# A change to a kernel

A Trainium2 kernel in raw Bass. Each change is traced through the code before it is run; then its result is given, and at the end why.

## The kernel

This version passes the check below. Parts that the changes do not touch are left out, as marked.

~~~python
from contextlib import ExitStack
import numpy as np
import concourse.bass as bass
from concourse import mybir
F32 = mybir.dt.float32
F16 = mybir.dt.float16
I32 = mybir.dt.int32
ALU = mybir.AluOpType
ACT = mybir.ActivationFunctionType
AX = mybir.AxisListType
P = 128
N_NODES = 3125
D = 256
KD = D // P
# ... lines 15 to 17 left out
NP = NT * P
LAST = N_NODES - (NT - 1) * P
REL_ROW = -(-LAST // 32) * 32
EROWS = 80
ECOLS = N_EDGES // EROWS
BLOCK = 125
KB = ECOLS // BLOCK
# ... lines 25 to 29 left out
BANKS = 3
# ... lines 31 to 39 left out
KH = HID // P
LAYERS = 3
# ... lines 42 to 49 left out
BANK = 512
# ... lines 51 to 76 left out
def at_start(k):
    return isinstance(k, int) and k == 0
def tile_loop(engine, step, n=2, ahead=0, behind=0):
    first = max(1, -(-behind // n))
    whole = (NT - ahead) // n
# ... lines 82 to 92 left out
def rows(t):
    return bass.ds(t * P, P)
def used_rows(t, whole=False):
# ... lines 96 to 104 left out
def build_counts(nc, ins, cst, dr):
    with ExitStack() as ctx:
        sb = lambda n, s, d=F32: ctx.enter_context(nc.sbuf_tensor(n, s, d))
        sem = cst.semaphores.stage("graph_")
        pb = lambda n: ctx.enter_context(nc.psum_tensor(n, [P, BANK], F32))
# ... lines 110 to 125 left out
        first = sb("first", [EROWS, KB])
# ... lines 127 to 142 left out
        ps = [pb(f"ps_counts{i}") for i in range(2 * BANKS)]
# ... lines 144 to 148 left out
        beyond_ready, counted, block_ready, begin_ready = (sem("beyond_ready"), sem("counted"), sem("block_ready"),
                                                           sem("begin_ready"))
# ... lines 151 to 172 left out
        with nc.Block() as block:
            @block.sync
            def _(sp):
# ... lines 176 to 186 left out
                sp.dma_start(dr.x0[N_NODES:NP, :], zeros[0:NP - N_NODES, :]).then_inc(filled, 16)
                sp.wait_ge(filled, 16 * 2)
            @block.gpsimd
            def _(pool):
# ... lines 191 to 230 left out
                nc.gpsimd.memset(cst.counts[:, :, STEPS * WSTEP * WIN:NP], 0.0).then_inc(padded, 1)
            @block.vector
            def _(dve):
# ... lines 234 to 398 left out
                dve.sem_inc(slow_finished, 1)
# ... lines 400 to 408 left out
            def _(pe):
                pe.sem_inc(bank_done, BANKS * 2)
# ... lines 411 to 478 left out
            def _(act):
                act.dma_start(raw[:, 2], ins["edge_type_16"].rearrange("(p e) -> p e", p=EROWS)).then_inc(edge_loaded, 16)
                nc.scalar.preload_act_table(ACT.Copy)
                act.sem_inc(moved, BANKS * 2)
                def step(it, b):
                    for a in range(BANKS):
                        act.wait_ge(bank_done, (it + 2) * BANKS + a + 1)
                        nc.scalar.copy(cst.counts[:, :, bass.ds((it * BANKS + a) * SUB * WIN, SUB * WIN)].rearrange("p s (j n) -> p s j n", j=SUB),
                                       ps[b * BANKS + a][:, 0:SUB * PLACES].rearrange("p (j s n) -> p s j n", j=SUB, n=WIN)).then_inc(moved, 1)
# ... lines 488 to 505 left out
def load_layer(sp, ins, cst, layer):
    for k in range(KD):
        sp.dma_start(cst.layer_weights[:, k, 0:D], ins["L0_gnn_W_self"][layer, rows(k), :]).then_inc(cst.layer_loaded, 16)
        sp.dma_start(cst.layer_weights[:, k, D:2 * D], ins["L0_gnn_W_neigh"][layer, rows(k), :]).then_inc(cst.layer_loaded, 16)
    sp.dma_start(cst.layer_bias, ins["L0_gnn_bias"][layer].partition_broadcast(P)).then_inc(cst.layer_loaded, 16)
def project(nc, ins, cst, dr, layer, source, parts, room, stages, earlier, source_stored):
    norm = layer == 0
    sem = cst.semaphores.stage(f"proj{layer}_")
    weights, bias, w_loaded = cst.layer_weights, cst.layer_bias, cst.layer_loaded
    w_count = 16 * LAYER_LOADS * (layer + 1)
    B = 4
# ... lines 517 to 521 left out
    stored = [sem(f"stored{b}") for b in range(2)]
# ... lines 523 to 530 left out
    def load(sp, t, b, use):
        if source_stored is not None:
            sp.wait_ge(source_stored[b % 2], use * 32 + (b // 2 + 1) * 16)
        sp.dma_start(h[b], source[rows(t), :]).then_inc(h_loaded[b], 16)
    def sync(sp):
        def step(k, b):
            t = k * B + b
            if not past(t + B):
                sp.wait_ge(normed if norm else turned, t + 1)
                if source_stored is not None:
                    sp.sem_inc(row_free, 1)
                load(sp, t + B, b, k + 1)
            sp.wait_ge(own_ready, t + 1)
            sp.dma_start(dr.own[rows(t), :], own[b % 2][:]).then_inc(stored[b % 2], 16)
# ... lines 545 to 597 left out
    def vector(dve):
# ... lines 599 to 604 left out
        def step(k, buf):
# ... lines 606 to 617 left out
            if not early(t - 2):
                dve.wait_ge(stored[b], (k * 2 + buf // 2) * 16)
            nc.vector.tensor_tensor(own[b][:], ps_o[b][:, 0:D], bias, ALU.add).then_inc(own_ready, 1)
        dve.wait_ge(w_loaded, w_count)
        if earlier is not None:
            dve.wait_ge(earlier.lo_ready, NT)
            for b in range(2):
                dve.wait_ge(earlier.stored[b], 16 * uses(b))
# ... lines 626 to 642 left out
    stages.own_ready, stages.lo_ready, stages.stored = own_ready, lo_ready, stored
    return stages
def aggregate(nc, ins, cst, dr, tag, parts, target, room, stages, mine, earlier, following=None, relu=False, residual=None,
              mixture=None, next_layer=None):
    sem = cst.semaphores.stage(tag)
    own, total, out, ps = room.own_in, room.total, room.out, room.ps
    loaded = [sem(f"loaded{b}") for b in range(2)]
    stored = [sem(f"stored{b}") for b in range(2)]
    summed, taken, ready = sem("summed"), sem("taken"), sem("ready")
    if mixture is not None:
        E, router, router_bias, gamma, beta, logit = mixture
        before, inner, xn, xT, stats = room.before, room.inner, room.xn, room.xT, room.stats
        weights, bias, scale, shift = room.router, room.bias, room.scale, room.shift
# ... lines 656 to 663 left out
    def sync(sp):
        def load(t, b):
            sp.dma_start(own[b], dr.own[rows(t), :]).then_inc(loaded[b], 16)
            if residual is not None:
                sp.dma_start(before[b], residual[rows(t), :]).then_inc(loaded[b], 16)
        def store_tokens(u, b):
            sp.wait_ge(normed, u + 1)
            sp.dma_start(dr.tokens[rows(u), :], xn[b][:]).then_inc(tokens_stored[b], 16)
        def step(k, b):
# ... lines 673 to 676 left out
            sp.dma_start(target[rows(t), :], out[b][:]).then_inc(stored[b], 16)
# ... lines 678 to 681 left out
        for b in range(2):
            sp.wait_ge(mine.stored[b], 16)
# ... lines 684 to 686 left out
        if mixture is not None:
            sp.dma_start(weights[:], router.rearrange("(k p) e -> p k e", p=P)).then_inc(w_loaded, 16)
            for to, row in ((bias[:], router_bias), (scale, gamma), (shift, beta)):
                sp.dma_start(to, row.partition_broadcast(P)).then_inc(w_loaded, 16)
        for b in range(2):
            sp.wait_ge(mine.stored[b], 16 * uses(b))
        loop(sp, step)
        if mixture is not None:
            store_tokens(NT - 1, (NT - 1) % 2)
            for b in range(2):
                sp.wait_ge(stored[b], 16 * uses(b))
# ... lines 698 to 754 left out
    def vector(dve):
        def token(u, b, stores):
# ... lines 757 to 765 left out
            nc.vector.tensor_tensor(xn[b][:], inner[b][:], shift, ALU.add).then_inc(normed, 1)
        def keep_logit(u, b):
            dve.wait_ge(scored, u + 1)
            nc.vector.tensor_tensor(tile_of(logit, u), ps_l[b][:, 0:E], bias[:], ALU.add).then_inc(logit_ready, 1)
        def step(k, b):
            t = k * 2 + b
            dve.wait_ge(summed, t + 1)
            if not at_start(k):
                dve.wait_ge(stored[b], k * 16)
# ... lines 775 to 801 left out
        if earlier is not None:
            for b in range(2):
                dve.wait_ge(earlier.stored[b], 16 * uses(b))
        if mixture is not None:
            for b in range(2):
                dve.wait_ge(mine.stored[b], 16 * uses(b))
            dve.sem_inc(logit_ready, 2)
# ... lines 809 to 814 left out
    stages.taken, stages.stored = taken, stored
    return stages
def run_layers(nc, ins, cst, dr, parts, mixture):
    sources, targets = (dr.x0, dr.h1, dr.h2), (dr.h1, dr.h2, dr.x1)
    with ExitStack() as ctx:
        sb = lambda n, s, d=F32: ctx.enter_context(nc.sbuf_tensor("layer_" + n, s, d))
# ... lines 821 to 824 left out
        room.own_in, room.total, room.out = [a[:] for a in pair("own_in", [P, D])], pair("total", [P, D]), pair("out", [P, D])
        room.hn = [a[:] for a in room.total]
        room.before, room.scale, room.shift = cst.layer_rows[0:2], cst.layer_rows[2], cst.layer_rows[3]
        room.inner, room.xn, room.xT = room.rest, room.own, room.hT
        E, odd = mixture[0], cst.layer_rows[4]
        room.stats = [[odd[:, (i * 2 + b) * 10:(i * 2 + b + 1) * 10] for b in range(2)] for i in range(2)]
        room.router, room.bias = odd[:, 40:40 + KD * E].rearrange("p (k e) -> p k e", k=KD), odd[:, 40 + KD * E:40 + (KD + 1) * E]
        room.ps_t, room.ps_n, room.ps_o = bank("ps_t", [P, KD, P]), bank("ps_n", [P, BANK]), bank("ps_o", [P, BANK])
        room.ps = bank("ps", [P, 2 * D])
        projects, sums = [Stages() for _ in range(LAYERS)], [Stages() for _ in range(LAYERS)]
        for layer in range(LAYERS):
            first, last = layer == 0, layer == LAYERS - 1
# ... lines 837 to 869 left out
def tile_ends(nc, engine, plan, experts):
    _, ends = nc.values_load_multi_w_load_instructions(plan.bounds[0:1, experts, 1:2].rearrange("p e c -> p (e c)"),
                                                       engines=[engine.engine], min_val=1, max_val=plan.most)
    return ends
def route(nc, cst, dr, tag, E, logit, plan, expert_weights):
    with ExitStack() as ctx:
        sb = lambda n, s, d=F32: ctx.enter_context(nc.sbuf_tensor(tag + n, s, d))
        sem = cst.semaphores.stage(tag)
        pb = lambda n, s: ctx.enter_context(nc.psum_tensor(tag + n, s, F32))
# ... lines 879 to 886 left out
        chosen = sb("chosen", [P, 2, NT, E])
# ... lines 888 to 892 left out
        ends = sb("ends", [P, E])
# ... lines 894 to 908 left out
        consts, numbered = sem("consts"), sem("numbered")
# ... lines 910 to 912 left out
        with nc.Block(no_gpsimd_drain=True) as block:
# ... lines 914 to 943 left out
            def _(dve):
                dve.wait_ge(consts, 1)
                wide = lambda a: a.unsqueeze(2).to_broadcast([P, NT, E])
                for c in range(2):
# ... lines 948 to 955 left out
                    nc.vector.tensor_tensor(chosen[:, c], key[:], wide(least[:]), ALU.is_equal)
                    dve.drain()
                    if c == 0:
                        nc.vector.scalar_tensor_tensor(logit[:], chosen[:, c], -3e38, logit[:], ALU.mult, ALU.add)
                        dve.drain()
                nc.vector.tensor_tensor(either[:], chosen[:, 0], chosen[:, 1], ALU.add).then_inc(picked, 1)
# ... lines 962 to 973 left out
                dve.drain()
                nc.vector.tensor_tensor_scan(ends[:], ones[:], tiles[:], 0.0, ALU.mult, ALU.add)
                dve.drain()
# ... lines 977 to 982 stand in the diff
                dve.drain()
                nc.vector.scalar_tensor_tensor(upto[:], base[:].unsqueeze(2).to_broadcast([P, E, NT]), float(P), upto[:],
                                               ALU.mult, ALU.add)
# ... lines 986 to 990 left out
                for c in range(2):
                    nc.vector.tensor_tensor(chosen[:, c], slot[:], chosen[:, c], ALU.mult)
                dve.drain()
                nc.vector.tensor_reduce(slot_f[:], chosen[:], AX.X, ALU.add)
# ... lines 995 to 1014 left out
                nc.vector.reciprocal(plan.weight[0][:], least[:])
                dve.drain()
                nc.vector.tensor_tensor(plan.weight[1][:], plan.weight[0][:], ratio[:], ALU.mult)
# ... lines 1018 to 1022 left out
                nc.vector.tensor_scalar(second, ps_token[1][:, 0:MT], 0.0, float(NP), ALU.not_equal, ALU.mult)
# ... lines 1024 to 1034 left out
            def _(pool):
# ... lines 1036 to 1043 left out
                iota(spare_row[:], [[0, 1]], 1, 2 * NP - HALF)
                iota(number[:], [[1, P], [0, NT]], 0).then_inc(numbered, 1)
                pool.wait_ge(token_ready, 1)
                for b in range(2):
                    pool.indirect_dma_start(expert_weights.fetched[:, b, :], None, dr.tokens, bass.IndirectOffsetOnAxis(
                        ap=plan.token[:, b:b + 1], axis=0)).then_inc(expert_weights.fetch_done[b], 16)
def open_experts(ctx, nc, cst, tag, experts, w1, w2, b1, buffers, shelf=()):
    weights = Weights()
    sb = lambda n, s: ctx.enter_context(nc.sbuf_tensor(tag + n, s, F32))
    sem = cst.semaphores.stage(tag)
    homes = list(shelf) + [sb(f"rows{b}", [P, KH * D])[:] for b in range(2 * buffers - len(shelf))]
    weights.up = [homes[2 * b].rearrange("p (k h) -> p k h", k=KD) for b in range(buffers)]
    weights.down = [homes[2 * b + 1].rearrange("p (k d) -> p k d", k=KH) for b in range(buffers)]
    weights.b1, weights.b1_rows, weights.b1_loaded = b1, sb("b1_rows", [experts * KH, P]), sem("b1_loaded")
    weights.fetched, weights.fetch_done = sb("fetched", [P, 2, D]), [sem(f"fetch_done{b}") for b in range(2)]
# ... lines 1059 to 1061 left out
def load_expert(sp, weights, e, b):
    sp.dma_start(weights.up[b], weights.w1[bass.ds(e, 1)].rearrange("a (k p) h -> p (a k) h", p=P)).then_inc(
        weights.loaded[b], 16)
    sp.dma_start(weights.down[b], weights.w2[bass.ds(e, 1)].rearrange("a (k p) d -> p (a k) d", p=P)).then_inc(
        weights.loaded[b], 16)
def run_experts(nc, cst, dr, tag, weights, b2, function, plan):
    with ExitStack() as ctx:
        sb = lambda n, s, d=F32: ctx.enter_context(nc.sbuf_tensor(tag + n, s, d))
        sem = cst.semaphores.stage(tag)
        pb = lambda n, s: ctx.enter_context(nc.psum_tensor(tag + n, s, F32))
        E, B = weights.experts, weights.buffers
        up, down, w_loaded = weights.up, weights.down, weights.loaded
# ... lines 1074 to 1076 left out
        fetched, fetch_done = weights.fetched, weights.fetch_done
        x, x_ready = sb("x", [P, D]), sem("x_ready")
        index_ready, fetch_begun, fetch_ready = sem("index_ready"), sem("fetch_begun"), sem("fetch_ready")
        index, row = (sb(n, [P, 2], I32) for n in ("index", "row"))
# ... lines 1081 to 1083 left out
        ps_x, ps_y, ps_b = pb("ps_x", [P, KD, P]), pb("ps_y", [P, BANK]), pb("ps_b", [P, BANK])
        ps_h = [pb(f"ps_h{c}", [P, BANK]) for c in range(KH)]
        b1_turned, b2_loaded = sem("b1_turned"), sem("b2_loaded")
        x_turned, xT_ready = sem("x_turned"), sem("xT_ready")
        h_ready, hT_ready, y_product, y_ready = sem("h_ready"), sem("hT_ready"), sem("y_product"), sem("y_ready")
        y_stored, y_free = sem("y_stored"), sem("y_free")
        row_ready, store_begun = sem("row_ready"), sem("store_begun")
        most = max_tiles(E)
        def expert_loop(step, ends):
            for e in range(E):
                step(e, e // B, e % B, ends[e - 1] if e > 0 else 0, ends[e])
        with nc.Block(no_gpsimd_drain=True) as block:
            @block.sync
            def _(sp):
                sp.dma_start(b2_all[:], b2.partition_broadcast(P)).then_inc(b2_loaded, 16)
                for e in range(E - B):
                    sp.wait_ge(y_ready, plan.ends_sp[e] + 1)
# ... lines 1101 to 1107 stand in the diff
                    pool.sem_inc(fetch_ready, 1)
                    pool.wait_ge(index_ready, k * 2 + (b + 1))
                    pool.wait_ge(x_ready, k * 2 + (b + 1))
# ... lines 1111 to 1123 stand in the diff
                for b in range(2):
# ... lines 1125 to 1140 stand in the diff
                nc.tensor.transpose(ps_b[:, 0:E * KH], b1_rows[:], cst.ident[0:E * KH, 0:E * KH]).then_inc(b1_turned, 1)
                def turn(q):
                    pe.wait_ge(x_ready, q + 1)
# ... lines 1144 to 1147 left out
                def step(e, k, b, start, end):
                    with pe.Fori(start, end) as q:
# ... lines 1150 to 1157 left out
                        pe.wait_ge(y_ready, q + 1)
# ... lines 1159 to 1166 left out
            def _(act):
# ... lines 1168 to 1171 left out
                def step(e, k, b, start, end):
                    with act.Fori(start, end) as q:
                        for c in range(KH):
                            act.wait_ge(h_ready, q * KH + (c + 1))
                            nc.scalar.activation(hT[:, c, :], ps_h[c][:, 0:P], function,
                                                 bias=b1_col[:, bass.ds(e * KH + c, 1)]).then_inc(hT_ready, 1)
                        act.wait_ge(fetch_ready, q + 3)
                        act.wait_ge(x_turned, q + 2)
                        nc.scalar.copy(x[:], fetched[:, bass.ds(q % 2, 1), :].rearrange("p a d -> p (a d)")).then_inc(
                            x_ready, 1)
                expert_loop(step, plan.ends_act)
            @block.vector
            def _(dve):
                dve.sem_inc(y_ready, 1)
                nc.vector.tensor_copy(index[:], plan.token[:, 2:4]).then_inc(index_ready, 2)
                dve.wait_ge(fetch_ready, 1)
                nc.vector.tensor_copy(x[:], fetched[:, 0, :]).then_inc(x_ready, 1)
                dve.wait_ge(x_turned, 1)
                nc.vector.tensor_copy(xT[:], ps_x[:]).then_inc(xT_ready, 1)
                dve.wait_ge(fetch_ready, 2)
                nc.vector.tensor_copy(x[:], fetched[:, 1, :]).then_inc(x_ready, 1)
                dve.wait_ge(b2_loaded, 16)
                def step(e, k, b, start, end):
                    with dve.Fori(start, end) as q:
                        dve.wait_ge(x_turned, q + 2)
                        nc.vector.tensor_copy(xT[:], ps_x[:]).then_inc(xT_ready, 1)
                        dve.wait_ge(fetch_ready, q + 3)
                        nc.vector.tensor_copy(index[:, bass.ds(q % 2, 1)], plan.token[:, bass.ds(q + 4, 1)]).then_inc(index_ready, 1)
                        dve.wait_ge(y_product, q + 1)
                        dve.wait_ge(y_free, q + 1)
                        nc.vector.tensor_copy(row[:, bass.ds(q % 2, 1)], plan.row[:, bass.ds(q, 1)]).then_inc(row_ready, 1)
                        nc.vector.tensor_tensor(y[:, bass.ds(q % 2, 1), :].rearrange("p a d -> p (a d)"), ps_y[:, 0:D],
                                                b2_all[:, bass.ds(e, 1), :].rearrange("p a d -> p (a d)"),
                                                ALU.add).then_inc(y_ready, 1)
                end = 0
# ... lines 1207 to 1219 stand in the diff
    with ExitStack() as ctx:
        tag = "relate_"
        sb = lambda n, s, d=F32: ctx.enter_context(nc.sbuf_tensor(tag + n, s, d))
# ... lines 1223 to 1229 stand in the diff
        vectors = sb("vectors", [P, D])
        ps = [ctx.enter_context(nc.psum_tensor(tag + f"ps{b}", [P, 2 * D], F32)) for b in range(HEAD)]
        got = [sem(f"got{b}") for b in range(B)]
        stored, hn_stored, red_stored = ([sem(f"{n}{b}") for b in range(2)] for n in ("stored", "hn_stored", "red_stored"))
# ... lines 1234 to 1236 left out
        v_loaded, cleared, v_hi_ready, v_rest_ready, rels_ready = (sem("v_loaded"), sem("cleared"), sem("v_hi_ready"),
# ... lines 1238 to 1241 left out
        def sums_loop(engine, step):
            for t in range(HEAD + 2):
                step(t, t // 2, t % 2, t if t < HEAD else t % 2)
            with engine.Fori(HEAD // 2 + 1, NT // 2) as k:
                for b in range(2):
                    step(k * 2 + b, k, b, b)
            step(NT - 1, NT // 2, 0, 0)
        with nc.Block() as block:
            @block.sync
# ... lines 1251 to 1267 stand in the diff
                    sp.wait_ge(red_ready, t + 1)
# ... lines 1269 to 1275 stand in the diff
                sums_loop(sp, store_sums)
                for b in range(2):
                    sp.wait_ge(stored[b], 16 * uses(b))
                    sp.wait_ge(hn_stored[b], 16 * uses(b))
# ... lines 1280 to 1285 stand in the diff
                def source(s):
                    for d in range(HEAD):
                        last = nc.tensor.matmul(ps[d][:], cst.counts[:, bass.ds(s, 1), d * P:(d + 1) * P].rearrange("p a d -> p (a d)"),
                                                tile_of(parts, s), start=at_start(s), stop=isinstance(s, int) and s == NT - 1)
                        if isinstance(s, int) and s == NT - 1:
# ... lines 1291 to 1293 left out
                with pe.Fori(1, NT - 1) as s:
# ... lines 1295 to 1299 left out
                def step(t, k, b, bank):
                    if isinstance(t, int) and t < HEAD:
                        return
                    pe.wait_ge(red_ready, t - HEAD + 1 if isinstance(t, int) and t < HEAD + 2 else t - 1)
                    for s in range(NT):
                        last = nc.tensor.matmul(ps[bank][:], cst.counts[:, s, bass.ds(t * P, P)], parts[:, s, :],
# ... lines 1306 to 1309 left out
            def _(act):
# ... lines 1311 to 1334 left out
                act.wait_ge(v_loaded, 16)
                nc.scalar.copy(parts[rels, NT - 1, 0:D], vectors[rels, :]).then_inc(v_hi_ready, 1)
                act.wait_ge(v_rest_ready, 1)
                nc.scalar.activation(parts[rels, NT - 1, D:2 * D], rest[0][rels, :], ACT.Copy,
                                     scale=LO_SCALE).then_inc(rels_ready, 1)
            @block.vector
            def _(dve):
# ... lines 1342 to 1353 left out
                    nc.vector.tensor_tensor(rest[b][:], hn[b][:], tile_of(parts, u)[:, 0:D], ALU.subtract).then_inc(rest_ready, 1)
                def step(k, b):
                    t = k * B + b
# ... lines 1357 to 1371 stand in the diff
                        norm_of(t - 1, before_use, before_d)
                    dve.wait_ge(taken, t + 1)
                    nc.vector.bn_stats(small[d][:, 0:6], out[d][:])
# ... lines 1375 to 1388 left out
                dve.wait_ge(v_loaded, 16)
                nc.vector.tensor_tensor(rest[0][rels, :], vectors[rels, :], parts[rels, NT - 1, 0:D],
                                        ALU.subtract).then_inc(v_rest_ready, 1)
                def keep_sums(t, k, b, bank):
                    dve.wait_ge(summed, t + 1)
                    if early(t - 2):
                        dve.wait_ge(stored[b], 16 * uses(b))
                    else:
                        dve.wait_ge(red_stored[b], k * 16)
                    nc.vector.tensor_copy(mixed[b][:], ps[bank][:, 0:D])
                    dve.drain()
                    nc.vector.scalar_tensor_tensor(out[b][:], ps[bank][:, D:2 * D], 1.0 / LO_SCALE, mixed[b][:], ALU.mult,
# ... lines 1401 to 1403 left out
def combine(nc, cst, dr, tag, plan, tokens, base, gamma, output):
    with ExitStack() as ctx:
        sb = lambda n, s, d=F32: ctx.enter_context(nc.sbuf_tensor(tag + n, s, d))
# ... lines 1407 to 1413 stand in the diff
        ps = [ctx.enter_context(nc.psum_tensor(tag + f"ps{b}", [P, BANK], F32)) for b in range(B)]
        got = [sem(f"got{b}") for b in range(B)]
        stored = [sem(f"stored{b}") for b in range(2)]
        weights_ready, mixed, var_ready, std_ready = sem("weights_ready"), sem("mixed"), sem("var_ready"), sem("std_ready")
        inverted, centred, ready = sem("inverted"), sem("centred"), sem("ready")
        loop = lambda engine, step: tile_loop(engine, step, n=B, ahead=2, behind=B)
        buffer = lambda k, b: (k * 2 + b // 2, b % 2)
        with nc.Block() as block:
# ... lines 1422 to 1429 stand in the diff
                    if not past(t + B):
                        load(t + B, b)
                    if not early(t - 1):
                        store(t - 1, b - 1)
                def store(u, b):
                    sp.wait_ge(ready, u + 1)
                    if past(u + 1):
                        sp.dma_start(output[u * P:N_NODES, :], out[b % 2][0:LAST, :]).then_inc(stored[b % 2], 16)
                    else:
                        sp.dma_start(output[rows(u), :], out[b % 2][:]).then_inc(stored[b % 2], 16)
                for b in range(B):
                    load(b, b)
                    if b == 0:
                        sp.dma_start(scale[:], gamma.partition_broadcast(P)).then_inc(w_loaded, 16)
                tile_loop(sp, step, n=B, ahead=B, behind=2)
                store(NT - 1, NT - 1)
                for b in range(2):
                    sp.wait_ge(stored[b], 16 * uses(b))
            @block.tensor
# ... lines 1449 to 1460 stand in the diff
            def _(act):
                nc.scalar.preload_act_table(ACT.Sqrt)
                def spread_weights(t, b):
                    if not early(t - 2):
                        act.wait_ge(mixed, t - 1)
                    nc.scalar.activation(weigh[0][b][:], cst.ident[:], ACT.Copy, scale=plan.weight[0][:, bass.ds(t, 1)])
                    nc.scalar.activation(weigh[1][b][:], cst.ident[:], ACT.Copy,
                                         scale=plan.weight[1][:, bass.ds(t, 1)]).then_inc(weights_ready, 1)
# ... lines 1469 to 1478 left out
            def _(dve):
# ... lines 1480 to 1482 left out
                def norm_of(u, b):
                    nc.vector.scalar_tensor_tensor(normal[b % 2][:], ps[b][:, 0:D], small[b % 2][:, 6:7], scale[:], ALU.subtract,
                                                   ALU.mult).then_inc(centred, 1)
                def last_of(u, use, d):
                    dve.wait_ge(centred, u + 1)
                    dve.wait_ge(inverted, u + 1)
                    if not early(u - 2):
                        dve.wait_ge(stored[d], use * 16)
                    nc.vector.scalar_tensor_tensor(out[d][:], normal[d][:], small[d][:, 9:10], tile_of(base, u), ALU.mult,
                                                   ALU.add).then_inc(ready, 1)
                def step(k, b):
# ... lines 1494 to 1497 left out
                    dve.wait_ge(mixed, t + 1)
                    nc.vector.bn_stats(small[d][:, 0:6], ps[b][:, 0:D])
# ... lines 1500 to 1513 left out
def load_gru_rows(sp, ins, cst, w_rows):
    for i, n in enumerate(("L1_gnn_w_ih", "L1_gnn_w_hh")):
        sp.dma_start(w_rows[:, i], ins[n].rearrange("(g p) d -> p g d", p=P)).then_inc(cst.gru_rows_loaded, 16)
def gru(nc, ins, cst, dr, w_rows, sums, states, source, result, stats, E, router, router_bias, beta, tokens, logit):
    G = 3 * D
    GC = G // P
    with ExitStack() as ctx:
        sb = lambda n, s, d=F32: ctx.enter_context(nc.sbuf_tensor("gru_" + n, s, d))
        sem = cst.semaphores.stage("gru_")
        pb = lambda n, s: ctx.enter_context(nc.psum_tensor("gru_" + n, s, F32))
        B = 4
        wT = sb("wT", [P, 2, KD, G])
        bias = sb("bias", [P, 2, G])
        both = sb("both", [P, 2 * D])
        x = [[sb(f"x{b}_{i}", [P, D]) for i in range(2)] for b in range(B)]
        before = [sb(f"before{b}", [P, D]) for b in range(B)]
# ... lines 1530 to 1539 left out
        ps_t = [pb(f"ps_t{b}", [P, 2, KD, P]) for b in range(2)]
        ps_g = [pb(f"ps_g{b}", [P, 2 * D]) for b in range(2)]
        ps_n = [pb(f"ps_n{b}", [P, 2, D]) for b in range(2)]
        b_loaded, w_turned = sem("b_loaded"), sem("w_turned")
# ... lines 1544 to 1553 left out
        s_weights, s_bias, shift = sb("router", [P, KD, E]), sb("router_bias", [P, E]), sb("shift", [P, D])
        dev, inv = sb("dev", [P, NT]), sb("inv", [P, NT])
        scoreT = [sb(f"scoreT{b}", [P, KD, P]) for b in range(2)]
        ps_s, ps_l = pb("ps_s", [P, 2, KD, P]), pb("ps_l", [P, NT, E])
        turned_home = lambda u: ps_s[:, u % 2] if u < TAIL else ps_t[u % 2][:, 0]
        r_loaded, shift_loaded, kept, stored = sem("r_loaded"), sem("shift_loaded"), sem("kept"), sem("stored")
        measured, dev_ready, inv_ready = sem("measured"), sem("dev_ready"), sem("inv_ready")
        s_turned, sT_ready, scored = sem("s_turned"), sem("sT_ready"), sem("scored")
        parts_of = [slice(0, PART_A), slice(PART_A, PART_B), slice(PART_B, NT)]
# ... lines 1563 to 1570 stand in the diff
                        sp.wait_ge(used, t - (B - 1))
# ... lines 1572 to 1580 stand in the diff
                    sp.dma_start(dr.tokens[rows(u), :], tile_of(tokens, u)).then_inc(stored, 16)
                sp.wait_ge(stored, 16 * NT)
            @block.tensor
            def _(pe):
                pe.wait_ge(cst.gru_rows_loaded, 32)
                for n in range(2 * GC):
# ... lines 1587 to 1589 left out
                    for c in range(KD):
                        last = nc.tensor.transpose(w_banks[n % len(w_banks)][:, c * P:(c + 1) * P],
                                                   w_rows[:, i, g, c * P:(c + 1) * P], cst.ident[:])
# ... lines 1593 to 1601 left out
                def step(k, b):
# ... lines 1603 to 1606 left out
                    if not (at_start(k) and b < 2):
# ... lines 1608 to 1617 left out
                def turn_token(u, copied):
                    pe.wait_ge(kept, u + 1)
                    if copied > 0:
                        pe.wait_ge(sT_ready, copied)
                    for c in range(KD):
# ... lines 1623 to 1628 stand in the diff
                                                start=c == 0, stop=c == KD - 1, skip_group_check=True)
                    last.then_inc(scored, 1)
                def score_some(t):
                    for u in TURNED_AT.get(t - 1, ()):
                        score(u)
                    together = TURNED_AT.get(t, ())
# ... lines 1635 to 1641 stand in the diff
                        score_some(k * B + b)
                loop(pe, step_and_score)
                score_some(NT)
# ... lines 1645 to 1650 left out
            def _(act):
# ... lines 1652 to 1658 left out
                def deviation(i):
                    act.wait_ge(measured, i + 1)
                    nc.scalar.activation(dev[:, parts_of[i]], stats[:, parts_of[i], 1], ACT.Sqrt, bias=cst.eps[:]).then_inc(
# ... lines 1662 to 1667 left out
                def step(k, b):
                    t, d = k * B + b, b % 2
                    if not past(t + 1):
                        if not (at_start(k) and b == 0):
                            act.wait_ge(product, t)
                        copy_turned(t + 1, 1 - d)
                    if isinstance(t, int):
# ... lines 1675 to 1698 left out
            def _(dve):
# ... lines 1700 to 1702 left out
                dve.wait_ge(b_loaded, 32)
                nc.vector.tensor_tensor(both[:], bias[:, 0, 0:2 * D], bias[:, 1, 0:2 * D], ALU.add)
# ... lines 1705 to 1717 left out
                def step(k, b):
# ... lines 1719 to 1721 left out
                    nc.vector.tensor_tensor(hidden[d][:], ps_n[d][:, 1, :], bias[:, 1, 2 * D:G], ALU.add)
                    nc.vector.tensor_tensor(cand[d][:], ps_n[d][:, 0, :], bias[:, 0, 2 * D:G], ALU.add)
                    dve.drain()
                    dve.sem_inc(pre_ready, 1)
                    if not (at_start(k) and b == 0):
# ... lines 1727 to 1735 left out
                    if not isinstance(t, int):
                        return
                    for i, after in enumerate((PART_A, PART_B)):
                        if t == after:
                            dve.drain()
                            dve.sem_inc(measured, 1)
# ... lines 1742 to 1756 left out
                dve.sem_inc(measured, 1)
# ... lines 1758 to 1762 left out
                dve.wait_ge(r_loaded, 32)
                dve.wait_ge(scored, NT)
                nc.vector.tensor_tensor(logit[:], ps_l[:], s_bias[:].unsqueeze(1).to_broadcast([P, NT, E]), ALU.add)
            @block.gpsimd
            def _(pool):
                pool.wait_ge(shift_loaded, 16)
                for u in range(NT):
                    pool.wait_ge(kept, u + 1)
                    nc.gpsimd.tensor_tensor(tile_of(result, u), tile_of(result, u), shift[:], ALU.add)
def four_blocks(nc, ins, out):
    scratch = lambda n, r, c=D: nc.dram_tensor(n, [r, c], F32, kind="Internal").ap()
    dr = Scratch()
    dr.x0, dr.x1, dr.x2 = (scratch(f"x{i}", NP) for i in range(3))
    dr.h1, dr.h2 = scratch("h1", NP), scratch("h2", NP)
# ... lines 1777 to 1782 stand in the diff
        cst.semaphores = Semaphores(nc)
        cst.ident, cst.ones, cst.before = sb("ident", [P, P]), sb("ones", [P, P]), sb("before", [P, P])
        cst.eps = sb("eps", [P, 1])
        w_rows = sb("gru_rows", [P, 2, 3 * KD, D])
        with ExitStack() as graph:
            gb = lambda n, s, d=F32: graph.enter_context(nc.sbuf_tensor(n, s, d))
            cst.counts = gb("counts", [P, NT, NP], F16)
# ... lines 1790 to 1792 left out
            if True:
                cst.layer_weights = w_rows[:, 0, 0:2 * KD, :].rearrange("p (k c) d -> p k (c d)", k=KD)
                cst.layer_bias = w_rows[:, 0, 2 * KD, :]
                cst.layer_rows = [w_rows[:, 1, i, :] for i in range(3 * KD)]
# ... lines 1797 to 1799 left out
                with nc.sbuf_tensor("parts", [P, NT, 2 * D], F16) as parts:
                    run_layers(nc, ins, cst, dr, parts, (E0, ins["L0_ffn_Wr"], ins["L0_ffn_br"], ins["L0_ffn_gamma"],
                                                         ins["L0_ffn_beta"], logit0))
            def plan_for(stack, tag, experts):
                pb = lambda n, s, d=F32: stack.enter_context(nc.sbuf_tensor(tag + n, s, d))
# ... lines 1805 to 1810 stand in the diff
            with ExitStack() as mix:
                plan = plan_for(mix, "mix0_", E0)
                cst.semaphores.clear()
                with ExitStack() as matrices:
                    weights = open_experts(matrices, nc, cst, "experts0_", E0, ins["L0_ffn_W1"], ins["L0_ffn_W2"],
                                           ins["L0_ffn_b1"], 2, shelf=[
                                               w_rows[:].rearrange("p i c d -> p (i c d)")[:, i * KH * D:(i + 1) * KH * D]
# ... lines 1818 to 1821 left out
                with nc.sbuf_tensor("parts_rel", [P, NT, 2 * D], F16) as parts:
                    relate(nc, ins, cst, dr, plan, parts, w_rows)
        E1 = ins["L1_ffn_gate_w"].shape[1]
        x3, stats3 = sb("x3", [P, NT, D]), sb("x3_stats", [P, NT, 2])
        with ExitStack() as mix:
# ... lines 1827 to 1829 left out
            gru(nc, ins, cst, dr, w_rows, dr.red, dr.hn, dr.x2, x3, stats3, E1, ins["L1_ffn_gate_w"], ins["L1_ffn_gate_b"],
# ... lines 1831 to 1842 left out
    arrays, ins = {}, {}
# ... lines 1844 to 1846 left out
        ins[name] = nc.dram_tensor(f"in_{name}", a.shape, mybir.dt.from_np(a.dtype), kind="ExternalInput").ap()
# ... lines 1848 to 1851 left out
~~~

## The check

Each version is built for the chip and then run in the instruction-level simulator with its race detector on. The run must end, and the outputs must be finite and agree with the reference within bounds. A version can fail by a data race, a semaphore race, a deadlock, NaN or inf, wrong values, a read of memory that it has not written, or a refusal by the build. The simulator fills memory that was never written with NaN and refuses most reads of bytes that still belong to an earlier tile. The race detector takes semaphore waits and drains, with what follows from them, as order. Queue order serves between TensorE's matmuls and transposes, except in the row-tile case below; on another engine it does not order a compute instruction's write after an earlier compute instruction's read, whatever the distance. It also counts as data races, when nothing orders them, two engines on one PSUM bank and 32-partition quadrant, reads included; two matmuls from different row tiles of one tiling mode into one bank and quadrant; and two Pool instructions in which different Q7 cores both read or both write the same 16 partitions, the cores being counted from each operand's start partition. A wait on an engine's compute instruction covers its earlier compute instructions. Most reads of SBUF or PSUM bytes last written under another tensor's name are refused, padding included.

## Change 1, to the kernel above

~~~diff
--- before.py
+++ after.py
@@ -977,6 +977,7 @@
                 nc.vector.tensor_copy(plan.bounds[:, :, 1], ends[0:1, :])
                 nc.vector.tensor_tensor(base[:], ends[:], tiles[:], ALU.subtract)
                 dve.drain()
+                nc.vector.tensor_scalar(plan.last_tile[:], ends[0:1, E - 1:E], -1.0, None, ALU.add)
                 nc.vector.tensor_copy(plan.bounds[:, :, 0], base[0:1, :]).then_inc(bounds_ready, 1)
                 nc.vector.tensor_tensor(upto[:].rearrange("p e t -> p (e t)"), upto[:].rearrange("p e t -> p (e t)"),
                                         ps_sum[:, 0:NT * E], ALU.subtract)
@@ -1101,7 +1102,7 @@
                     load_expert(sp, weights, e + B, e % B)
             @block.gpsimd
             def _(pool):
-                total = pool.value_load(plan.bounds[0:1, E - 1, 1:2], min_val=1, max_val=most)
+                last_tile = pool.value_load(plan.last_tile[:], min_val=E - 1, max_val=most)
                 pool.sem_inc(y_free, 2)
                 def fetch(k, b):
                     pool.wait_ge(fetch_done[b], k * 16 + 16)
@@ -1111,13 +1112,14 @@
                     pool.sem_inc(fetch_begun, 1)
                     pool.indirect_dma_start(fetched[:, b, :], None, dr.tokens, bass.IndirectOffsetOnAxis(
                         ap=index[:, b:b + 1], axis=0)).then_inc(fetch_done[b], 16)
-                def store(k, b):
-                    first = isinstance(k, int) and k == 0 and b == 0
-                    if not first:
+                def store(k, b, free_one=True):
+                    if free_one:
                         pool.wait_ge(y_stored, k * 32 + b * 16)
                         pool.sem_inc(y_free, 1)
                     pool.wait_ge(row_ready, k * 2 + (b + 1))
                     pool.wait_ge(y_ready, k * 2 + (b + 2))
+                    store_one(b)
+                def store_one(b):
                     pool.sem_inc(store_begun, 1)
                     pool.indirect_dma_start(dr.chosen, bass.IndirectOffsetOnAxis(ap=row[:, b:b + 1], axis=0), y[:, b, :],
                                             None).then_inc(y_stored, 16)
@@ -1125,16 +1127,23 @@
                     fetch(0, b)
                 for b in range(2):
                     fetch(1, b)
-                    store(0, b)
-                pairs = nc.s_assert_within((total + 1) // 2 + 1, 3, most // 2 + 2,
-                                           skip_runtime_bounds_check_because="an expert has a tile")
-                with pool.Fori(2, pairs) as k:
+                    store(0, b, free_one=b > 0)
+                last = nc.s_assert_within(last_tile // 2, (E - 1) // 2, most // 2,
+                                          skip_runtime_bounds_check_because="an expert has a tile")
+                with pool.Fori(2, last + 1) as k:
                     for b in range(2):
                         fetch(k, b)
                         store(k - 1, b)
-                pool.wait_ge(y_stored, pairs * 32 - 32)
                 for b in range(2):
-                    pool.wait_ge(fetch_done[b], pairs * 16 + 16)
+                    pool.wait_ge(fetch_done[b], last * 16 + 32)
+                    pool.sem_inc(fetch_ready, 1)
+                    if b == 0:
+                        pool.wait_ge(y_stored, last * 32)
+                        pool.sem_inc(y_free, 1)
+                    pool.wait_ge(row_ready, last * 2 + (b + 1))
+                    pool.wait_ge(y_ready, last * 2 + (b + 2))
+                    store_one(b)
+                pool.wait_ge(y_stored, last * 32 + 32)
             @block.tensor
             def _(pe):
                 pe.wait_ge(b1_loaded, 16)
@@ -1207,13 +1216,9 @@
                 for e in range(E):
                     begin, (end,) = end, tile_ends(nc, dve, plan, slice(e, e + 1))
                     step(e, e // B, e % B, begin, end)
-                total = dve.value_load(plan.bounds[0:1, E - 1, 1:2], min_val=1, max_val=most)
-                dve.wait_ge(store_begun, total + 0)
+                dve.drain()
                 dve.sem_inc(row_ready, 1)
                 dve.sem_inc(y_ready, 1)
-                dve.wait_ge(fetch_begun, total + 2)
-                dve.sem_inc(index_ready, 1)
-                dve.sem_inc(x_ready, 1)
 def relate(nc, ins, cst, dr, plan, parts, w_rows):
     rels = slice(REL_ROW, REL_ROW + N_REL)
     HEAD = 8
@@ -1223,7 +1228,7 @@
         pair = lambda n, s, d=F32: [sb(f"{n}{b}", s, d) for b in range(2)]
         sem = cst.semaphores.stage(tag)
         B = 4
-        y = [[w_rows[:, c, b, :] for c in range(2)] for b in range(B)]
+        y = [w_rows[:, 0:2, b, :] for b in range(B)]
         x = [w_rows[:, b // 2, B + b % 2, :] for b in range(B)]
         mixed, out, small = pair("mixed", [P, D]), pair("out", [P, D]), pair("small", [P, 10])
         hn, rest = pair("hn", [P, D]), pair("rest", [P, D])
@@ -1251,17 +1256,16 @@
             def _(sp):
                 def load(t, b):
                     sp.dma_start(x[b], dr.x1[rows(t), :]).then_inc(got[b], 16)
-                    for c in range(2):
-                        sp.dma_start(y[b][c], dr.chosen[bass.ds(c * NP + t * P, P), :]).then_inc(got[b], 16)
+                    sp.dma_start(y[b], dr.both_choices[rows(t)]).then_inc(got[b], 16)
                 def store_normed(u, b):
                     sp.wait_ge(normed, u + 1)
                     sp.dma_start(dr.hn[rows(u), :], hn[b % 2][:]).then_inc(hn_stored[b % 2], 16)
                 def step(k, b):
                     t = k * B + b
                     sp.wait_ge(taken, t + 1)
+                    sp.dma_start(dr.x2[rows(t), :], out[b % 2][:]).then_inc(stored[b % 2], 16)
                     if not past(t + B):
                         load(t + B, b)
-                    sp.dma_start(dr.x2[rows(t), :], out[b % 2][:]).then_inc(stored[b % 2], 16)
                     if not early(t - 1):
                         store_normed(t - 1, b + 1)
                 def store_sums(t, k, b, bank):
@@ -1269,7 +1273,6 @@
                     sp.dma_start(dr.red[rows(t), :], out[b][:]).then_inc(red_stored[b], 16)
                 for b in range(B):
                     load(b, b)
-                sp.dma_start(vectors[rels, :], ins["L1_gnn_relvectors"]).then_inc(v_loaded, 16)
                 tile_loop(sp, step, n=B, ahead=B, behind=2)
                 store_normed(NT - 1, NT - 1)
                 load_gru_rows(sp, ins, cst, w_rows)
@@ -1280,6 +1283,7 @@
                     sp.wait_ge(red_stored[b], 16 * uses(b))
             @block.gpsimd
             def _(pool):
+                pool.dma_start(vectors[rels, :], ins["L1_gnn_relvectors"]).then_inc(v_loaded, 16)
                 nc.gpsimd.memset(parts[REL_ROW:P, NT - 1, :], 0.0).then_inc(cleared, 1)
             @block.tensor
             def _(pe):
@@ -1357,15 +1361,15 @@
                     use, d = buffer(k, b)
                     behind = not early(t - 1)
                     before_use, before_d = buffer(k, b - 1) if b > 0 else buffer(k - 1, B - 1)
-                    dve.wait_ge(got[b], k * 48 + 48)
-                    nc.vector.scalar_tensor_tensor(mixed[d][:], y[b][0], plan.weight[0][:, bass.ds(t, 1)], x[b],
+                    dve.wait_ge(got[b], k * 32 + 32)
+                    nc.vector.scalar_tensor_tensor(mixed[d][:], y[b][:, 0, :], plan.weight[0][:, bass.ds(t, 1)], x[b],
                                                    ALU.mult, ALU.add).then_inc(begun, 1)
                     if behind:
                         inverse_of(t - 1, before_d)
                     if not early(t - 2):
                         dve.wait_ge(stored[d], use * 16)
                     dve.wait_ge(begun, t + 1)
-                    nc.vector.scalar_tensor_tensor(out[d][:], y[b][1], plan.weight[1][:, bass.ds(t, 1)], mixed[d][:],
+                    nc.vector.scalar_tensor_tensor(out[d][:], y[b][:, 1, :], plan.weight[1][:, bass.ds(t, 1)], mixed[d][:],
                                                    ALU.mult, ALU.add).then_inc(taken, 1)
                     if behind:
                         dve.wait_ge(inverted, t)
@@ -1407,7 +1411,7 @@
         pair = lambda n, s, d=F32: [sb(f"{n}{b}", s, d) for b in range(2)]
         sem = cst.semaphores.stage(tag)
         B = 4
-        y = [[sb(f"y{b}_{c}", [P, D]) for c in range(2)] for b in range(B)]
+        y = [sb(f"y{b}", [P, 2, D]) for b in range(B)]
         weigh = [pair(f"weigh{c}_", [P, P]) for c in range(2)]
         out, small, normal = pair("out", [P, D]), pair("small", [P, 10]), pair("normal", [P, D])
         scale, w_loaded = sb("gamma", [P, D]), sem("w_loaded")
@@ -1422,8 +1426,7 @@
             @block.sync
             def _(sp):
                 def load(t, b):
-                    for c in range(2):
-                        sp.dma_start(y[b][c][:], dr.chosen[bass.ds(c * NP + t * P, P), :]).then_inc(got[b], 16)
+                    sp.dma_start(y[b][:], dr.both_choices[rows(t)]).then_inc(got[b], 16)
                 def step(k, b):
                     t = k * B + b
                     sp.wait_ge(mixed, t + 1)
@@ -1449,12 +1452,12 @@
             def _(pe):
                 def step(k, b):
                     t = k * B + b
-                    pe.wait_ge(got[b], k * 32 + 32)
+                    pe.wait_ge(got[b], k * 16 + 16)
                     pe.wait_ge(weights_ready, t + 1)
                     if not early(t - B):
                         pe.wait_ge(centred, t - (B - 1))
                     for c in range(2):
-                        nc.tensor.matmul(ps[b][:, 0:D], weigh[c][b % 2][:], y[b][c][:], start=c == 0, stop=False)
+                        nc.tensor.matmul(ps[b][:, 0:D], weigh[c][b % 2][:], y[b][:, c, :], start=c == 0, stop=False)
                     nc.tensor.matmul(ps[b][:, 0:D], cst.ident[:], tile_of(tokens, t), start=False, stop=True).then_inc(mixed, 1)
                 loop(pe, step)
             @block.scalar
@@ -1563,8 +1566,10 @@
         with nc.Block() as block:
             @block.sync
             def _(sp):
-                for i, n in enumerate(("L1_gnn_b_ih", "L1_gnn_b_hh")):
-                    sp.dma_start(bias[:, i], ins[n].partition_broadcast(P)).then_inc(b_loaded, 16)
+                def load_router():
+                    sp.dma_start(s_weights[:], router.rearrange("(k p) e -> p k e", p=P)).then_inc(r_loaded, 16)
+                    sp.dma_start(s_bias[:], router_bias.partition_broadcast(P)).then_inc(r_loaded, 16)
+                    sp.dma_start(shift[:], beta.partition_broadcast(P)).then_inc(shift_loaded, 16)
                 def step(k, b):
                     t = k * B + b
                     if not at_start(k):
@@ -1572,9 +1577,11 @@
                     sp.dma_start(x[b][0][:], sums[rows(t), :]).then_inc(loaded[b], 16)
                     sp.dma_start(x[b][1][:], states[rows(t), :]).then_inc(loaded[b], 16)
                     sp.dma_start(before[b][:], source[rows(t), :]).then_inc(loaded[b], 16)
-                sp.dma_start(s_weights[:], router.rearrange("(k p) e -> p k e", p=P)).then_inc(r_loaded, 16)
-                sp.dma_start(s_bias[:], router_bias.partition_broadcast(P)).then_inc(r_loaded, 16)
-                sp.dma_start(shift[:], beta.partition_broadcast(P)).then_inc(shift_loaded, 16)
+                    if at_start(k) and b == 0:
+                        for i, n in enumerate(("L1_gnn_b_ih", "L1_gnn_b_hh")):
+                            sp.dma_start(bias[:, i], ins[n].partition_broadcast(P)).then_inc(b_loaded, 16)
+                    if at_start(k) and b == B - 1:
+                        load_router()
                 loop(sp, step)
                 for u in range(NT):
                     sp.wait_ge(kept, u + 1)
@@ -1623,6 +1630,8 @@
                         last = nc.tensor.transpose(turned_home(u)[:, c, :], tokens[:, u, c * P:(c + 1) * P], cst.ident[:])
                     last.then_inc(s_turned, 1)
                 def score(u):
+                    if u == 0:
+                        pe.wait_ge(r_loaded, 32)
                     pe.wait_ge(sT_ready, u + 1)
                     for c in range(KD):
                         last = nc.tensor.matmul(ps_l[:, u, :], scoreT[u % 2][:, c, :], s_weights[:, c, :],
@@ -1635,7 +1644,6 @@
                     for u in together:
                         turn_token(u, together[0])
                 turn(0, 1)
-                pe.wait_ge(r_loaded, 32)
                 def step_and_score(k, b):
                     step(k, b)
                     if isinstance(k, int):
@@ -1777,6 +1785,7 @@
     dr.own, dr.hn, dr.red = scratch("own", NP), scratch("hn", NP), scratch("red", NP)
     dr.packed = nc.dram_tensor("packed", [N_EDGES + 2 * P, 1], I32, kind="Internal").ap()
     dr.tokens, dr.chosen = scratch("tokens", NP), scratch("chosen", 2 * NP + P)
+    dr.both_choices = dr.chosen[0:2 * NP, :].rearrange("(c n) d -> n c d", c=2)
     with ExitStack() as ctx:
         sb = lambda n, s, d=F32: ctx.enter_context(nc.sbuf_tensor(n, s, d))
         cst = Resident()
@@ -1805,6 +1814,7 @@
                 plan = Plan()
                 plan.weight = [pb(f"weight{c}", [P, NT]) for c in range(2)]
                 plan.bounds = pb("bounds", [1, experts, 2], I32)
+                plan.last_tile = pb("last_tile", [1, 1], I32)
                 plan.most = max_tiles(experts)
                 plan.token, plan.row = (pb(n, [P, max_tiles(experts) + 6], I32) for n in ("token", "row"))
                 return plan
~~~

### Trace

1. The hunks, in order.
- `route`, dve: new `tensor_scalar` writes `plan.last_tile` ([1,1] I32) from `ends[0:1, E-1:E]`.
- `run_experts`, pool: loads `last_tile` instead of `total`; `store` gains `free_one`; loop bound becomes `last + 1`; new tail on `fetch_done`, `fetch_ready`, `y_stored`, `y_free`, `row_ready`, `y_ready`.
- `run_experts`, dve tail: waits on `store_begun` and `fetch_begun` and the extra increments of `index_ready` and `x_ready` go; `dve.drain()` comes.
- `relate`: `y[b]` becomes `w_rows[:, 0:2, b, :]`, one DMA; `got` counts 32; the `dr.x2` store moves ahead of `load`; the `vectors` DMA moves to pool.
- `combine`: `y[b]` is [P,2,D], one DMA; `got` counts 16.
- `gru`: bias and router loads move into `step`; the `r_loaded` wait moves into `score(0)`.
- `four_blocks`: view `dr.both_choices`; tensor `plan.last_tile`.

2. `plan.last_tile`. Its read of `ends` follows the drain after the scan. An fp32 source with an I32 output matches the form of `tensor_copy(plan.bounds..., ends...)`, and T−1 is a small exact integer. The next dve instruction carries `then_inc(bounds_ready, 1)`, and a wait on an engine's compute instruction covers its earlier compute instructions. Pool reads it in the next Block, where it read `plan.bounds` before. The end of `route` is partly left out; any order covering `bounds` covers this earlier write.

3. Counts in `run_experts`, with T tiles, q = 0..T−1, and n = 2k+b.
- `x_ready`: 2 from dve, then 1 per q from act; final T+2.
- `index_ready`: 2, then 1 per q; final T+2.
- `row_ready`: T, plus 1 in the tail; final T+1.
- `y_ready`: 1 + T + 1; final T+2.
- `last` = (T−1)//2. T=7 gives 3, T=8 gives 3, T=25 gives 12.

4. Do the fetches end? `fetch(k, b)` runs for k = 0..last and waits `index_ready` and `x_ready` at 2k+b+1, at most 2·last+2. That is T+1 for odd T and T for even T, both within T+2, so the removed extra increments are not needed. `fetch_ready` gets 2·last+2 from the fetches and 2 from the tail: T+3 (odd) or T+2 (even). The consumers need q+3 ≤ T+2. For T=8 the final value is 10 and q=7 needs 10. `fetch_done[b]` ends at 16 (from `route`) + 16·(last+1) = last·16+32, equal to the tail wait.

5. Is there a cycle in the tail? For T=8, last=3. Tail b=0 raises `fetch_ready` to 9, which frees dve q=6. It waits `y_stored` 96, raises `y_free`, waits `row_ready` 7 and `y_ready` 8, and stores n=6. Tail b=1 raises `fetch_ready` to 10; q=7 runs and gives `row_ready` 8 and `y_ready` 9. `y_free` is 2 plus one for each n = 1..2·last, so 2·last+2 = 8, which meets q+1 = 8. PE's turn for q=6 needs `x_ready` 8, given by act at q=5 under `fetch_ready` 8, inside the loop. For T=7, tail b=1 waits `row_ready` 8 and `y_ready` 9, both met by the dve tail increments. No deadlock in either parity.

6. The `y_stored` waits. In the loop, store n is issued only after `wait_ge(y_stored, 16n)`, so one store is in flight at a time and each wait has a single way of being met. In the tail, b=0 waits last·32, all earlier stores. b=1 has no `y_stored` wait, so stores 2·last and 2·last+1 are in flight together on one semaphore. The only later wait is `last * 32 + 32`, the full total, which needs both. The semaphore side closes.

7. The two tail stores as memory accesses. Both are `pool.indirect_dma_start(dr.chosen, ...ap=row[:, b:b + 1]...)`, and nothing orders them. The Trainium skill, "DMA: Bandwidth & Descriptors", states that two DMAs on the same queue are not ordered and that only the first one's completion semaphore orders them. Do they write the same bytes of `dr.chosen`?
- Odd T (T=7): n=7 is a dummy store. `row[:, 1]` and `y[:, 1, :]` last came from q=5, so it rewrites tile 5's real rows, already complete, beside tile 6's store. Real rows of different tiles differ.
- Padding slots: `dr.chosen` has 2·NP+P rows, and `iota(spare_row[:], [[0, 1]], 1, 2 * NP - HALF)` gives one spare row per partition, which fits the P rows above 2·NP. So a padded slot at partition p goes to row 2·NP+p in every tile.
- The lines that fill `plan.row` are left out, so the exact use of `spare_row` is not printed.

8. Which tiles are in flight together? For even T they are T−2 and T−1; for odd T they are T−1 and T−2 again, the latter through the dummy. Tile T−1 is the last expert's last tile and is padded unless its count is a multiple of 128. Tile T−2 is padded only if it closes the previous expert, meaning the last expert has one tile. With 6400 choices that needs an expert with at most 128 tokens, likely only for large E or skewed routing; E is not printed. Where both are padded, partition 127 of each writes the same spare row with no order. Separately, both instructions name the whole of `dr.chosen` as destination; whether a detector compares resolved rows or the named tensor, the Trainium skill does not say. The old code put `wait_ge(y_stored, 16n)` ahead of every store but the first, the dummy ones included, and that wait is what went.

9. The removed `store_begun` wait. The dve tail increments can now come before pool reaches its waits. For T=8, the wait `y_ready` ≥ 9 is reached by the q=7 add, and the tail increment to 10 follows a drain. `drain()` holds the sequencer increments until the q=T−1 copy and add are complete, so no count reaches a threshold ahead of its data. For odd T the dummy store reads `row[:, 1]` and `y[:, 1]`, which are no longer written. Behind the drain, an increment past an already met `wait_ge` does not change which increment meets it.

10. The last fetches read `index[:, b]`. dve rewrites that column at q under `fetch_ready` q+3, raised only after `fetch_done` of the fetch that read it; the tail keeps `wait_ge(fetch_done[b], ...)` ahead of each `sem_inc(fetch_ready, 1)`. The same waits order act's reads of `fetched`.

11. `relate` and `combine`. `both_choices[rows(t)]` is [128,2,256] with rows c·NP + t·P + p, the same bytes as before, and the partition dim leads on the SBUF side. `got` takes two DMAs (32) in `relate` and one (16) in `combine`, each waited at the full count. Store and load both sit behind `wait_ge(taken, t + 1)` and touch different tensors. The `vectors` DMA touches nothing the memset does, and act and dve wait on `v_loaded`.

12. `gru`. With behind=0, `first` = 1, so k=0 is a Python integer and both `at_start` branches fire. `b_loaded` reaches 32, `r_loaded` 32, `shift_loaded` 16. `score(0)` runs first among the scores and its wait precedes every read of `s_weights` on PE.

13. Weighing. Counts close in both parities and no deadlock appears. The riskiest change is the pair of tail stores into `dr.chosen` with no `y_stored` wait between them; no printed line orders them, and they overlap on spare rows when both tiles are padded. That overlap depends on the routing data, so the fault is possible, not certain. The forecast is a write-write race there, with a pass as the near alternative.

Verdict before the run: it fails with a data race (chance of passing: 48 in 100).

### Result

The version failed with a data race.

~~~text
RaceCondition: Single-core race (core 0)
WRITE(chosen) without proper synchronization with prior op WRITE(chosen) that updates experts1_y_stored to 976, but this WRITE only waited on experts1_y_stored >= 960 since its last clear or decrement (55 increments before that are not counted). Both are SDMA packets (numbered per (queue, engine) ring, over the whole run, in the order their producers registered them): prior is packet #245 on SWDGE queue 0 (qPoolDynamic) engine 15; current is packet #246 on SWDGE queue 0 (qPoolDynamic) engine 15: same ring (engine 15), but no packet from #245 up to (not including) #246 carries DMB or WB, and a  [cut]
Prior Instruction I-11195 :  PL DMACopy out=[dt.float32@chosen_set:[[256, 6528], [1, 256]]] in=[dt.float32@experts1_y_set:[[512, 128], [1, 256]], dt.int32@experts1_row_set:[[2, 128], [1, 1]], R[Pool_last_index_11193]] queue=qPoolDynamic mode=Copy oob_is_err=True cce_op=AluOpType.bypass single_packet=False ant_dge_precooked=False  update:S[experts1_y_stored]+=16
Current Instruction I-11205 :  PL DMACopy out=[dt.float32@chosen_set:[[256, 6528], [1, 256]]] in=[dt.float32@experts1_y_set+256:[[512, 128], [1, 256]], dt.int32@experts1_row_set+1:[[2, 128], [1, 1]], R[Pool_last_index_11203]] queue=qPoolDynamic mode=Copy oob_is_err=True cce_op=AluOpType.bypass single_packet=False ant_dge_precooked=False  update:S[experts1_y_stored]+=16
~~~

## Trying a fix

Steps 6 and 7 found it. 960 is the tail's `last * 32`, so `last` is 30; 976 is store 60's completion, for which store 61 never waits before writing `chosen`. The message is cut. The second tail store needs its own `y_stored` wait; nothing else printed repeats the slip.

~~~diff
--- before.py
+++ after.py
@@ -1138,6 +1138,6 @@
                     pool.wait_ge(fetch_done[b], last * 16 + 32)
                     pool.sem_inc(fetch_ready, 1)
+                    pool.wait_ge(y_stored, last * 32 + b * 16)
                     if b == 0:
-                        pool.wait_ge(y_stored, last * 32)
                         pool.sem_inc(y_free, 1)
                     pool.wait_ge(row_ready, last * 2 + (b + 1))
~~~

For b=0 the wait stays at 960; for b=1 it is 976, which only the completion of store 60 supplies, so the two writes are ordered. `fetch_ready` is raised before the wait and store 60 is already issued, so no cycle forms. `y_free` still ends at 62 and the final wait is 992. The remaining risk is `combine`, whose merged load and count of 16 likely run after the point of failure; its counts agree. Chance of passing: 90 in 100.

The patched version passed the check.

The run confirms that the wait for 976 orders the tail's last two stores and that nothing else stops the check, though the patched version was not run on a chip. The fault is cured with no order beyond the need. Given up is only the overlap of those two stores; the dropped last pair of fetches and the merged loads stay. That `combine` runs after the point of failure was a guess at left-out lines. No hunk was tested alone.

## Why change 1 failed

The deciding rule is from the Trainium skill, "DMA: Bandwidth & Descriptors": sharing a queue or an engine does not order a DMA's write after an earlier DMA's write, so the second must wait for the first one's completion semaphore. Before the change, each store but the first waited `k * 32 + b * 16`, its predecessor's completion, which protected these scatters.

The shared rows are likely spare rows for padded slots. `both_choices` reads only `0:2 * NP`, so likely no result depends on which write lands last. The lines that fill `plan.row` are not printed.

The trace in hindsight. Steps 6 to 8 decided it and hold: the b=1 store lost its `y_stored` wait, which left two writes to `dr.chosen` unordered.

The result settles step 13's doubt whether the race would occur: it does, in `experts1`, with 61 or 62 tiles. Step 8's question of resolved rows against the whole tensor is not answered outright; a report naming `experts1` and not `experts0`, which runs the same tail, favours resolved rows.

Points that rested on left-out lines include step 7's "row 2·NP+p", since the printed base is `2 * NP - HALF` with `HALF` unprinted, step 5's wait for PE's turn, and step 12's "behind=0".

To carry over. When a loop's last trips are peeled into a hand-written tail, list the waits each DMA had inside the loop and confirm that each peeled DMA keeps those whose hazard is still there. Two indirect stores into one DRAM tensor, issued from Pool as here, need a wait for the first one's completion or an explicit drain on Pool between them, unless their index rows, padding rows included, are shown to be disjoint.
